# A change to a kernel

A Trainium2 kernel in raw Bass. Each change is traced through the code before it is run; then its result is given, and at the end why.

## The inputs

From the reference program:

~~~python
kernel_name = 'mk_dlrm_tower_d1_rec_r8_270b8a'
~~~

The reference program's inputs, by name, type and shape:

~~~text
dense_ctx: float32 [2048, 16]
ids: int32 [2048, 27]
tbl_0: float32 [12500, 128]
tbl_1: float32 [1250, 128]
tbl_2: float32 [1250, 128]
tbl_3: float32 [125000, 128]
tbl_4: float32 [1250, 128]
tbl_5: float32 [1000, 128]
tbl_6: float32 [12500, 128]
tbl_7: float32 [1250, 128]
tbl_8: float32 [1250, 128]
tbl_9: float32 [12500, 128]
tbl_10: float32 [1250, 128]
tbl_11: float32 [1000, 128]
tbl_12: float32 [12500, 128]
tbl_13: float32 [12500, 128]
tbl_14: float32 [1250, 128]
tbl_15: float32 [1000, 128]
tbl_16: float32 [12500, 128]
tbl_17: float32 [1000, 128]
tbl_18: float32 [1000, 128]
tbl_19: float32 [12500, 128]
tbl_20: float32 [1250, 128]
tbl_21: float32 [12500, 128]
tbl_22: float32 [1250, 128]
tbl_23: float32 [1250, 128]
tbl_24: float32 [1000, 128]
tbl_25: float32 [1000, 128]
tbl_26: float32 [1000, 128]
W_top1: float32 [367, 512]
b_top1: float32 [512]
W_top2: float32 [512, 256]
b_top2: float32 [256]
W_top3: float32 [256, 1]
~~~

## The kernel

This version passes the check below.

~~~python
import numpy as np
SAMPLES, DIM, FEATURES, DENSE = 2048, 128, 27, 16
TILE = 128
TILES = SAMPLES // TILE
UNIT_TILES = 2
UNIT = UNIT_TILES * TILE
UNITS = SAMPLES // UNIT
GROUPS, GROUP = 4, 32
HALF = GROUP // 2
PICKED_ROWS = {5: 1000, 11: 1000, 15: 1000, 17: 1000, 18: 1000, 24: 1000, 25: 1000, 26: 1000, 1: 1250, 2: 1250}
PICKED = list(PICKED_ROWS)
LAST_IN = range(1, UNITS)
GATHERED = [f for f in range(FEATURES) if f not in PICKED]
NP, NG = len(PICKED), len(GATHERED)
ORDER = GATHERED + PICKED[::-1]
CHUNKS = [-(-PICKED_ROWS[f] // 128) for f in PICKED]
FIRST = [sum(CHUNKS[:k]) for k in range(NP)]
ALL = sum(CHUNKS)
PICKS = [(u, k) for u in range(UNITS) for k in range(NP) if k < NP - 1 or u in LAST_IN]
BUNCHES = 2
BUNCH = max(CHUNKS) // BUNCHES
BUNCHES_IN_ALL = BUNCHES * len(PICKS)
FIRST_PICK = [sum(1 for v, _ in PICKS if v < u) for u in range(UNITS + 1)]
RING = 3
ID_SLOTS = 4
RAW = 4
LAST_SPLIT_AT = 30
SLOTS = 10
SKIPPED = 5
RUNS = 4
RUN = HALF * 2 // RUNS
SLOTS_BEFORE_LAST_RUN = 6
def bunches_in(n):
    u = n // UNIT_TILES + 1
    if u >= UNITS:
        return (0,) * SLOTS
    both = BUNCHES * (FIRST_PICK[u + 1] - FIRST_PICK[u])
    mine = both // 2 if n % UNIT_TILES else both - both // 2
    return tuple(int(slot != SKIPPED or mine == SLOTS) for slot in range(SLOTS))
SHIFTS = (FEATURES - 1) // 2
WRAPPED = FEATURES + SHIFTS
PARTS = 3
ANCHORS = FEATURES // PARTS
PAIRS = ANCHORS * SHIFTS
DENSE_IN = [11, 5, 0]
PART_ROWS = [PAIRS + d for d in DENSE_IN]
H1, H2 = 512, 256
H1C, H2C = H1 // 128, H2 // 128
MLP = H1C + H2C + 1
PER_BANK = 4
NB = -(-(NG + 1) // PER_BANK)
def gathered_in(n):
    return GATHERED if n // UNIT_TILES in LAST_IN else GATHERED + PICKED[-1:]
def bank_of(n, j):
    return j * PER_BANK, min(PER_BANK, len(gathered_in(n)) - j * PER_BANK)
def gathers_until(n, j):
    return sum(bank_of(m, j)[1] for m in range(n % 2, n + 1, 2))
TRIPS = [(2 * u, 2 * u + 2) for u in range(UNITS - 1)] + [(TILES - 2, TILES - 1), (TILES - 1, TILES)]
WHOLE = UNITS - 1
ROTATING = WHOLE - 1
ZT_TILES = 4
def results_in(n):
    u = n // 2 - 1
    if n % 2:
        return [(u, 2), (u, 3)] * (u >= 0) + [("pairs", n - 1)] + [(u, 4), (u, 5)] * (u >= 0)
    return [(u - 1, 6)] * (u >= 1) + [("pairs", n - 1)] * (n < TILES - 2) + [(u, 0), (u, 1)] * (n < TILES - 2)
RESULTS = [result for n in range(1, TILES - 1) for result in results_in(n)]
def first_layer_rows():
    rows = []
    dense = FEATURES * (FEATURES - 1) // 2
    for part in range(PARTS):
        for i in range(part * ANCHORS, (part + 1) * ANCHORS):
            for k in range(1, SHIFTS + 1):
                a, b = sorted((ORDER[i], ORDER[(i + k) % FEATURES]))
                rows.append(b * (b - 1) // 2 + a)
        rows += range(dense, dense + DENSE_IN[part])
        dense += DENSE_IN[part]
        rows += [-1] * (128 - PART_ROWS[part])
    return np.array(rows)
def row_numbers():
    return np.concatenate([n * np.arange(128)[:, None] + np.arange(n)[None, :] for n in CHUNKS], axis=1)
def build(nc, ids, picked_ids, tables, picked_tables, denseT, w1, b1, w2, b2, w3, ident_in, row_of_in, zeros_in, out):
    from contextlib import ExitStack
    import concourse.bass as bass
    from concourse import mybir
    from concourse.alu_op_type import AluOpType as ALU
    F32, F32R, I32, U32 = mybir.dt.float32, mybir.dt.float32r, mybir.dt.int32, mybir.dt.uint32
    ACT = mybir.ActivationFunctionType
    ctx = ExitStack()
    with ctx:
        def sb(name, shape, dt=F32):
            return ctx.enter_context(nc.sbuf_tensor(name, shape, dt))
        def pb(name, banks=1):
            return ctx.enter_context(nc.psum_tensor(name, [128, 512] if banks == 1 else [128, banks, 512], F32))
        def sem(name):
            return ctx.enter_context(nc.semaphore(name))
        ident = sb("ident", [128, 128])
        row_of = sb("row_of", [128, ALL])
        index = sb("index", [128, TILES, FEATURES], I32)
        ids_of = sb("ids_of", [128, ID_SLOTS, UNIT], I32)
        rows = sb("rows", [128, 2, NG + 1, DIM])
        hi = sb("hi", [128, ALL * DIM], F32R)
        lo = sb("lo", [128, ALL * DIM], F32R)
        onehot = sb("onehot", [128, RING, BUNCH, UNIT], F32R)
        pickedT = sb("pickedT", [128, 2, NP, UNIT])
        eT = sb("eT", [128, 2, TILE, FEATURES])
        pairs = sb("pairs", [128, WRAPPED, GROUP])
        packed = sb("packed", [128, FEATURES, SHIFTS])
        zT = sb("zT", [128, PARTS, ZT_TILES * TILE])
        w1s = sb("w1s", [128, PARTS, H1])
        w2s = sb("w2s", [128, H1C, H2])
        w3s = sb("w3s", [128, H2C])
        b1s = sb("b1s", [128, H1C])
        b2s = sb("b2s", [128, H2C])
        h1 = sb("h1", [128, H1C, UNIT])
        h2 = sb("h2", [128, H2C, UNIT])
        ys = sb("ys", [1, 2, UNIT])
        turned = pb("turned")
        dots = pb("dots", 2)
        pick = [pb(f"pick{k}") for k in range(2)]
        layer = [pb(f"layer{k}") for k in range(2)]
        numbers = pb("numbers")
        index_loaded = [sem("index_loaded_0"), sem("index_loaded_1"), sem("index_loaded_rest")]
        gathered = [[sem(f"gathered{k}_{j}") for j in range(NB)] for k in range(2)]
        ident_loaded, row_of_loaded, numbers_ready = sem("ident_loaded"), sem("row_of_loaded"), sem("numbers_ready")
        weights_loaded = sem("weights_loaded")
        table_loaded = [sem(f"table_loaded{k}") for k in range(NP)]
        ids_loaded = [sem(f"ids_loaded{k}") for k in range(ID_SLOTS)]
        hi_split, lo_split = sem("hi_split"), sem("lo_split")
        dots_cleared = sem("dots_cleared")
        turned_filled, turned_copied = sem("turned_filled"), sem("turned_copied")
        onehot_ready, onehot_used = sem("onehot_ready"), sem("onehot_used")
        pick_copied, picked_placed = sem("pick_copied"), sem("picked_placed")
        dots_filled, dots_regrouped = sem("dots_filled"), sem("dots_regrouped")
        pairs_packed = sem("pairs_packed")
        zturn_filled, zT_copied = sem("zturn_filled"), sem("zT_copied")
        dense_loaded = [sem(f"dense_loaded{k}") for k in range(2)]
        layer_filled, layer_copied = sem("layer_filled"), sem("layer_copied")
        y_stored = [sem(f"y_stored{k}") for k in range(2)]
        raw_halves = [pickedT[:, 1, :, :].rearrange("p f b -> p (f b)"), eT[:, 1, :, :].rearrange("p b f -> p (b f)")]
        def raw_of(k):
            if k == NP - 1:
                return zT[:, :, :].rearrange("p a b -> p (a b)")[:, 0:CHUNKS[k] * DIM]
            half, at = raw_halves[k % RAW // 2], k % 2 * max(CHUNKS) * DIM
            return half[:, at:at + CHUNKS[k] * DIM]
        def chunks_of(k):
            return slice(FIRST[k] * DIM, (FIRST[k] + CHUNKS[k]) * DIM)
        def bunch(i):
            (u, k), part = PICKS[i // BUNCHES], i % BUNCHES
            n = CHUNKS[k] // BUNCHES
            return u, k, range(FIRST[k] + part * n, FIRST[k] + (part + 1) * n)
        def zT_columns(trip):
            t0, t1 = TRIPS[trip]
            return slice(t0 % ZT_TILES * TILE, (t0 % ZT_TILES + t1 - t0) * TILE)
        def turned_bank(n, j):
            return pick[1] if n >= TILES - 2 and (NB * (n - TILES + 2) + j) % 2 else turned
        def layer_place(trip, m):
            t0, t1 = TRIPS[trip]
            bank = (layer[RESULTS.index((trip, m)) % 2] if trip < ROTATING
                    else [layer[0], layer[1], pick[0]][(MLP * (trip - ROTATING) + m) % 3])
            return bank, (t1 - t0) * TILE
        def pairs_bank(n):
            return layer[RESULTS.index(("pairs", n)) % 2] if n < TILES - 3 else numbers
        all_tables = tables | {PICKED[-1]: picked_tables[-1].rearrange("p (c d) -> (p c) d", d=DIM)}
        block = ctx.enter_context(nc.Block())
        @block.gpsimd
        def _(pool):
            for n in range(TILES):
                if n < 3:
                    pool.wait_ge(index_loaded[n], 16)
                for a, f in enumerate(gathered_in(n)):
                    if n >= 2 and a % PER_BANK == 0:
                        pool.wait_ge(turned_filled, NB * (n - 2) + a // PER_BANK + 1)
                    pool.indirect_dma_start(
                        rows[:, n % 2, a, :], None, all_tables[f],
                        bass.IndirectOffsetOnAxis(ap=index[:, n, f:f + 1].bitcast(U32), axis=0),
                    ).then_inc(gathered[n % 2][a // PER_BANK], 16)
        @block.sync
        def _(sp):
            by_tile = ids.rearrange("(n p) f -> p n f", p=TILE)
            def load_ids(i):
                u, k = PICKS[i]
                if i >= ID_SLOTS:
                    sp.wait_ge(onehot_ready, BUNCHES * (i - ID_SLOTS + 1))
                sp.dma_start(ids_of[:, i % ID_SLOTS, :],
                             picked_ids[k:k + 1, u * UNIT:(u + 1) * UNIT].partition_broadcast(128)
                             .rearrange("p o b -> p (o b)")).then_inc(ids_loaded[i % ID_SLOTS], 16)
            def load_dense(u):
                if u >= 2:
                    sp.wait_ge(layer_filled, MLP * (u - 2) + H1C)
                at = 0
                for part, d in enumerate(DENSE_IN):
                    if d:
                        sp.dma_start(zT[PAIRS:PAIRS + d, part, u % 2 * UNIT:(u % 2 + 1) * UNIT],
                                     denseT[at:at + d, u * UNIT:(u + 1) * UNIT]).then_inc(dense_loaded[u % 2], 16)
                        at += d
            def store_y(trip):
                t0, t1 = TRIPS[trip]
                sp.wait_ge(layer_copied, MLP * (trip + 1))
                sp.dma_start(out[t0 * TILE:t1 * TILE, :].rearrange("b o -> o b"),
                             ys[:, trip % 2, 0:(t1 - t0) * TILE]).then_inc(y_stored[trip % 2], 16)
            sp.dma_start(index[:, 0, :], by_tile[:, 0, :]).then_inc(index_loaded[0], 16)
            load_ids(0)
            load_ids(1)
            sp.dma_start(index[:, 1, :], by_tile[:, 1, :]).then_inc(index_loaded[1], 16)
            for k in range(2, NP):
                if k < ID_SLOTS:
                    load_ids(k)
                elif k > ID_SLOTS:
                    load_ids(k - 1)
                if RAW <= k < NP - 1:
                    sp.wait_ge(lo_split, k - RAW + 1)
                sp.dma_start(raw_of(k), picked_tables[k]).then_inc(table_loaded[k], 16)
                if k == RAW - 1:
                    sp.dma_start(index[:, 2:TILES, :], by_tile[:, 2:TILES, :]).then_inc(index_loaded[2], 16)
            load_ids(NP - 1)
            sp.dma_start(w1s[:, :, :], w1.rearrange("(a r) n -> r a n", a=PARTS)).then_inc(weights_loaded, 16)
            sp.dma_start(w2s[:, :, :], w2.rearrange("(c p) n -> p c n", p=128)).then_inc(weights_loaded, 16)
            sp.dma_start(w3s[:, :], w3).then_inc(weights_loaded, 16)
            sp.dma_start(b1s[:, :], b1).then_inc(weights_loaded, 16)
            sp.dma_start(b2s[:, :], b2).then_inc(weights_loaded, 16)
            for i in range(NP, len(PICKS)):
                if BUNCHES * (i - ID_SLOTS + 1) == LAST_SPLIT_AT - BUNCHES:
                    sp.wait_ge(lo_split, NP)
                    for part in range(1, PARTS):
                        r = PART_ROWS[part]
                        sp.dma_start(zT[r:128, part, :], zeros_in[0:128 - r, :]).then_inc(weights_loaded, 16)
                    load_dense(0)
                    load_dense(1)
                load_ids(i)
                u, k = PICKS[i]
                if k == NP // 2 and u >= 3:
                    store_y(u - 3)
                    load_dense(u - 1)
            load_dense(UNITS - 1)
            for trip in range(UNITS - 3, len(TRIPS)):
                store_y(trip)
            for k in range(2):
                sp.wait_ge(y_stored[k], 16 * len(range(k, len(TRIPS), 2)))
        @block.scalar
        def _(act):
            act.dma_start(row_of[:, :], row_of_in).then_inc(row_of_loaded, 16)
            act.dma_start(raw_of(0), picked_tables[0]).then_inc(table_loaded[0], 16)
            act.dma_start(raw_of(1), picked_tables[1]).then_inc(table_loaded[1], 16)
            act.dma_start(ident[:, :], ident_in).then_inc(ident_loaded, 16)
            def split_high(k):
                act.wait_ge(table_loaded[k], 16)
                nc.scalar.copy(hi[:, chunks_of(k)], raw_of(k)).then_inc(hi_split, 1)
            def copy_turned(n, j):
                if j == 0 and n >= 2:
                    act.wait_ge(dots_filled, RUNS * (n - 1))
                if j == 0 and n == 1:
                    act.wait_ge(lo_split, NP - 1)
                act.wait_ge(turned_filled, NB * n + j + 1)
                a, fs = bank_of(n, j)
                nc.scalar.copy(eT[:, n % 2, :, a:a + fs],
                               turned_bank(n, j)[:, 0:fs * TILE].rearrange("p (f b) -> p b f", f=fs))\
                  .then_inc(turned_copied, 1)
            picks_seen = [0]
            def copy_picks(count):
                for i in range(picks_seen[0], picks_seen[0] + count):
                    u, k, _ = bunch(i)
                    if i % BUNCHES == BUNCHES - 1:
                        if u >= 2 and k == 0:
                            act.wait_ge(picked_placed, 2 * UNIT_TILES * (u - 1))
                        act.wait_ge(onehot_used, i + 1)
                        nc.scalar.copy(pickedT[:, u % 2, NP - 1 - k, :], pick[i // BUNCHES % 2][:, 0:UNIT])\
                          .then_inc(pick_copied, 1)
                picks_seen[0] += count
            def place_picked(n, part):
                u, t = n // UNIT_TILES, n % UNIT_TILES
                if n >= 2 and part == 0:
                    act.wait_ge(dots_filled, RUNS * (n - 1))
                if part == 0:
                    act.wait_ge(pick_copied, FIRST_PICK[u + 1])
                at, to = ((0 if u in LAST_IN else 1), NP // 2) if part == 0 else (NP // 2, NP)
                nc.scalar.copy(eT[:, n % 2, :, NG + at:NG + to],
                               pickedT[:, u % 2, at:to, t * TILE:(t + 1) * TILE].rearrange("p f b -> p b f"))\
                  .then_inc(picked_placed, 1)
            def pack(n):
                act.wait_ge(dots_regrouped, n + 1)
                if n >= 1:
                    act.wait_ge(zturn_filled, n)
                flat = pairs[:, :, :].rearrange("p j i -> p (j i)")
                by_anchor = bass.AP(flat.tensor, flat.offset + GROUP,
                                    [list(flat.ap[0]), [GROUP + 1, FEATURES], [GROUP, SHIFTS]])
                nc.scalar.copy(packed[:, :, :], by_anchor).then_inc(pairs_packed, 1)
            def copy_zT(n):
                act.wait_ge(zturn_filled, n + 1)
                if n >= ZT_TILES:
                    act.wait_ge(layer_filled, MLP * (n // 2 - 2) + H1C)
                if n == 0:
                    act.wait_ge(lo_split, NP)
                at = n % ZT_TILES * TILE
                nc.scalar.copy(zT[0:PAIRS, :, at:at + TILE],
                               pairs_bank(n)[0:PAIRS, 0:PARTS * TILE].rearrange("p (a b) -> p a b", a=PARTS))\
                  .then_inc(zT_copied, 1)
            def copy_layer(trip, m):
                if trip == 0 and m == 0:
                    act.wait_ge(weights_loaded, 16 * (PARTS + 4))
                act.wait_ge(layer_filled, MLP * trip + m + 1)
                bank, n = layer_place(trip, m)
                if m < H1C:
                    op = nc.scalar.activation(h1[:, m, 0:n], bank[:, 0:n], ACT.Relu, bias=b1s[:, m:m + 1])
                elif m < H1C + H2C:
                    op = nc.scalar.activation(h2[:, m - H1C, 0:n], bank[:, 0:n], ACT.Relu,
                                              bias=b2s[:, m - H1C:m - H1C + 1])
                else:
                    if trip >= 2:
                        act.wait_ge(y_stored[trip % 2], 16 * (trip // 2))
                    op = nc.scalar.copy(ys[:, trip % 2, 0:n], bank[0:1, 0:n])
                op.then_inc(layer_copied, 1)
            act.wait_ge(row_of_loaded, 16)
            nc.scalar.copy(numbers[:, 0:ALL], row_of[:, :]).then_inc(numbers_ready, 1)
            split_high(0)
            split_high(1)
            for k in range(FIRST_PICK[1]):
                if k + 2 < NP:
                    split_high(k + 2)
                copy_picks(BUNCHES)
            for j in range(NB):
                copy_turned(0, j)
                copy_picks(bunches_in(0)[2 * j])
                copy_picks(bunches_in(0)[2 * j + 1])
                if j == 2:
                    place_picked(0, 0)
                elif j == 3:
                    place_picked(0, 1)
            for n in range(1, TILES - 2):
                u, b = n // 2 - 1, bunches_in(n)
                copy_turned(n, 0)
                copy_picks(b[0])
                copy_picks(b[1])
                copy_turned(n, 1)
                place_picked(n, 0)
                if u >= 0 and n % 2:
                    copy_layer(u, 2)
                    copy_layer(u, 3)
                elif u >= 1:
                    copy_layer(u - 1, 6)
                copy_picks(b[2])
                copy_picks(b[3])
                copy_turned(n, 2)
                place_picked(n, 1)
                copy_picks(b[4])
                copy_picks(b[5])
                copy_turned(n, 3)
                copy_picks(b[6])
                pack(n - 1)
                copy_picks(b[7])
                copy_picks(b[8])
                copy_zT(n - 1)
                copy_turned(n, 4)
                copy_picks(b[9])
                if u >= 0:
                    copy_layer(u, 4 if n % 2 else 0)
                    copy_layer(u, 5 if n % 2 else 1)
            n, u = TILES - 2, ROTATING
            copy_turned(n, 0)
            place_picked(n, 0)
            copy_turned(n, 1)
            place_picked(n, 1)
            copy_turned(n, 2)
            copy_layer(u - 1, 6)
            copy_turned(n, 3)
            copy_turned(n, 4)
            pack(n - 1)
            copy_zT(n - 1)
            copy_layer(u, 0)
            place_picked(n + 1, 0)
            copy_layer(u, 1)
            copy_turned(n + 1, 0)
            copy_layer(u, 2)
            pack(n)
            copy_layer(u, 3)
            copy_zT(n)
            copy_turned(n + 1, 1)
            copy_layer(u, 4)
            copy_layer(u, 5)
            place_picked(n + 1, 1)
            copy_turned(n + 1, 2)
            copy_layer(u, 6)
            copy_layer(WHOLE, 0)
            copy_layer(WHOLE, 1)
            copy_layer(WHOLE, 2)
            copy_turned(n + 1, 3)
            copy_layer(WHOLE, 3)
            copy_turned(n + 1, 4)
            copy_layer(WHOLE, 4)
            copy_layer(WHOLE, 5)
            pack(n + 1)
            copy_zT(n + 1)
            for m in range(6, MLP):
                copy_layer(WHOLE, m)
            for m in range(MLP):
                copy_layer(WHOLE + 1, m)
        @block.vector
        def _(dve):
            nc.vector.memset(dots[:, :, :], 0.0).then_inc(dots_cleared, 1)
            dve.wait_ge(numbers_ready, 1)
            def one_hots(i):
                u, k, chunks = bunch(i)
                n, at = len(chunks), i // BUNCHES
                if i % BUNCHES == 0:
                    dve.wait_ge(ids_loaded[at % ID_SLOTS], 16 * (at // ID_SLOTS + 1))
                if i >= RING:
                    dve.wait_ge(onehot_used, i - RING + 1)
                nc.vector.tensor_tensor(
                    onehot[:, i % RING, 0:n, :],
                    ids_of[:, at % ID_SLOTS, :].unsqueeze(1).to_broadcast([128, n, UNIT]),
                    numbers[:, chunks.start:chunks.stop].unsqueeze(2).to_broadcast([128, n, UNIT]),
                    ALU.is_equal).then_inc(onehot_ready, 1)
            def split_low(k):
                dve.wait_ge(hi_split, k + 1)
                part = chunks_of(k)
                nc.vector.tensor_tensor(lo[:, part], raw_of(k), hi[:, part].bitcast(F32),
                                        ALU.subtract).then_inc(lo_split, 1)
            def regroup(n):
                dve.wait_ge(dots_filled, RUNS * (n + 1))
                if n >= 1:
                    dve.wait_ge(pairs_packed, n)
                by_pair = dots[:, :, 0:HALF * FEATURES].rearrange("p h (q j) -> p j h q", q=HALF)
                nc.vector.transpose(pairs[:, 0:FEATURES, :].rearrange("p j (h q) -> p j h q", h=2), by_pair)
                nc.vector.transpose(pairs[:, FEATURES:WRAPPED, :].rearrange("p j (h q) -> p j h q", h=2),
                                    by_pair[:, 0:SHIFTS, :, :]).then_inc(dots_regrouped, 1)
            at = 0
            for k in range(FIRST_PICK[1]):
                for part in range(BUNCHES):
                    one_hots(at)
                    at += 1
                split_low(k)
            used = BUNCHES * FIRST_PICK[1]
            for n in range(TILES):
                used += sum(bunches_in(n))
                more = sum(bunches_in(n + 1)[0:SLOTS_BEFORE_LAST_RUN]) if n + 1 < TILES else 0
                while at < min(used + more + RING, BUNCHES_IN_ALL):
                    if at == LAST_SPLIT_AT:
                        split_low(NP - 1)
                    one_hots(at)
                    at += 1
                regroup(n)
        @block.tensor
        def _(pe):
            def turn_rows(n, j):
                pe.wait_ge(gathered[n % 2][j], 16 * gathers_until(n, j))
                if turned_bank(n, j) is pick[1]:
                    pe.wait_ge(pick_copied, len(PICKS))
                if n >= TILES - 2 and NB * n + j - 1 > NB * (TILES - 2):
                    pe.wait_ge(turned_copied, NB * n + j - 1)
                elif NB * n + j >= 1:
                    pe.wait_ge(turned_copied, min(NB * n + j, NB * (TILES - 2)))
                for c in range(bank_of(n, j)[1]):
                    op = nc.tensor.transpose(turned_bank(n, j)[:, c * TILE:(c + 1) * TILE],
                                             rows[:, n % 2, j * PER_BANK + c, :], ident[:, :])
                op.then_inc(turned_filled, 1)
            picks_done = [0]
            def picks(count):
                for i in range(picks_done[0], picks_done[0] + count):
                    u, k, chunks = bunch(i)
                    at = i // BUNCHES
                    bank = pick[at % 2]
                    if i % BUNCHES == 0 and at >= 2:
                        pe.wait_ge(pick_copied, at - 1)
                    if u <= 1 and i % BUNCHES == 0:
                        pe.wait_ge(lo_split, k + 1)
                    pe.wait_ge(onehot_ready, i + 1)
                    for c, chunk in enumerate(chunks):
                        part = slice(chunk * DIM, (chunk + 1) * DIM)
                        first = chunk == FIRST[k]
                        last = chunk == FIRST[k] + CHUNKS[k] - 1
                        nc.tensor.matmul(bank[:, 0:UNIT], hi[:, part], onehot[:, i % RING, c, :], start=first, stop=False)
                        op = nc.tensor.matmul(bank[:, 0:UNIT], lo[:, part], onehot[:, i % RING, c, :], start=False, stop=last)
                    op.then_inc(onehot_used, 1)
                picks_done[0] += count
            def dot_products(n, run):
                if run == 0:
                    pe.wait_ge(turned_copied, NB * (n + 1))
                    pe.wait_ge(picked_placed, 2 * (n + 1))
                    if n == 0:
                        pe.wait_ge(dots_cleared, 1)
                    else:
                        pe.wait_ge(dots_regrouped, n)
                h, first = run * RUN // HALF, run * RUN % HALF
                for q in range(first, first + RUN):
                    for g in range(GROUPS):
                        b = g * GROUP + h * HALF + q
                        op = nc.tensor.matmul(dots[g * 32:g * 32 + FEATURES, h, q * FEATURES:(q + 1) * FEATURES],
                                              eT[:, n % 2, b, :], eT[:, n % 2, b, :], start=True, stop=True,
                                              tile_position=(0, 32 * g))
                op.then_inc(dots_filled, 1)
            def wait_bank(result):
                e = RESULTS.index(result)
                if e >= 2:
                    kind, at = RESULTS[e - 2]
                    if kind == "pairs":
                        pe.wait_ge(zT_copied, at + 1)
                    else:
                        pe.wait_ge(layer_copied, MLP * kind + at + 1)
            def turn_pairs(n):
                pe.wait_ge(pairs_packed, n + 1)
                if n >= 1:
                    pe.wait_ge(zT_copied, n)
                if pairs_bank(n) is numbers:
                    pe.wait_ge(onehot_ready, BUNCHES_IN_ALL)
                else:
                    wait_bank(("pairs", n))
                for part in range(PARTS):
                    src = packed[:, part * ANCHORS:(part + 1) * ANCHORS, :].rearrange("p i k -> p (i k)")
                    op = nc.tensor.transpose(pairs_bank(n)[0:PAIRS, part * TILE:(part + 1) * TILE], src, ident[:, :])
                op.then_inc(zturn_filled, 1)
            def stay_busy(count, j):
                pe.wait_ge(turned_copied, NB * (TILES - 1) + j + 1)
                for _ in range(count):
                    nc.tensor.transpose(turned[:, 0:TILE], ident[:, :], ident[:, :])
            def dense_layer(trip, m):
                t0, t1 = TRIPS[trip]
                if trip == 0 and m == 0:
                    pe.wait_ge(weights_loaded, 16 * (PARTS + 4))
                if m == 0:
                    pe.wait_ge(zT_copied, t1)
                    pe.wait_ge(dense_loaded[min(trip, WHOLE) % 2], 32 * (min(trip, WHOLE) // 2 + 1))
                bank, n = layer_place(trip, m)
                result = MLP * trip + m
                if trip < ROTATING:
                    wait_bank((trip, m))
                else:
                    pe.wait_ge(layer_copied, max(result - 2, MLP * ROTATING))
                    if result == MLP * ROTATING:
                        pe.wait_ge(pick_copied, len(PICKS))
                cols = zT_columns(trip)
                if m < H1C:
                    terms = [(w1s[:, p, m * 128:(m + 1) * 128], zT[:, p, cols]) for p in range(PARTS)]
                elif m < H1C + H2C:
                    a = (m - H1C) * 128
                    terms = [(w2s[:, c, a:a + 128], h1[:, c, 0:n]) for c in range(H1C)]
                else:
                    terms = [(w3s[:, c:c + 1], h2[:, c, 0:n]) for c in range(H2C)]
                to = bank[0:128 if m < MLP - 1 else 1, 0:n]
                before = 0 if m < H1C + H2C else H1C
                for i, (w, x) in enumerate(terms):
                    if m >= H1C:
                        pe.wait_ge(layer_copied, MLP * trip + before + i + 1)
                    op = nc.tensor.matmul(to, w, x, start=i == 0, stop=i == len(terms) - 1)
                op.then_inc(layer_filled, 1)
            pe.wait_ge(ident_loaded, 16)
            for k in range(FIRST_PICK[1]):
                picks(BUNCHES)
            for j in range(NB):
                turn_rows(0, j)
                picks(bunches_in(0)[2 * j])
                picks(bunches_in(0)[2 * j + 1])
            for n in range(1, TILES - 2):
                u, b = n // 2 - 1, bunches_in(n)
                dot_products(n - 1, 0)
                turn_rows(n, 0)
                picks(b[0])
                picks(b[1])
                dot_products(n - 1, 1)
                turn_rows(n, 1)
                if u >= 0 and n % 2:
                    dense_layer(u, 2)
                    dense_layer(u, 3)
                elif u >= 1:
                    dense_layer(u - 1, 6)
                picks(b[2])
                picks(b[3])
                dot_products(n - 1, 2)
                turn_rows(n, 2)
                picks(b[4])
                picks(b[5])
                dot_products(n - 1, 3)
                turn_rows(n, 3)
                picks(b[6])
                picks(b[7])
                picks(b[8])
                turn_pairs(n - 1)
                turn_rows(n, 4)
                picks(b[9])
                if u >= 0:
                    dense_layer(u, 4 if n % 2 else 0)
                    dense_layer(u, 5 if n % 2 else 1)
            n, u = TILES - 2, ROTATING
            dot_products(n - 1, 0)
            turn_rows(n, 0)
            dot_products(n - 1, 1)
            turn_rows(n, 1)
            dot_products(n - 1, 2)
            turn_rows(n, 2)
            dot_products(n - 1, 3)
            dense_layer(u - 1, 6)
            turn_rows(n, 3)
            turn_rows(n, 4)
            dot_products(n, 0)
            turn_pairs(n - 1)
            dot_products(n, 1)
            dense_layer(u, 0)
            dot_products(n, 2)
            dense_layer(u, 1)
            dot_products(n, 3)
            turn_rows(n + 1, 0)
            dense_layer(u, 2)
            dense_layer(u, 3)
            turn_pairs(n)
            turn_rows(n + 1, 1)
            dense_layer(u, 4)
            dense_layer(u, 5)
            turn_rows(n + 1, 2)
            dense_layer(u, 6)
            dense_layer(WHOLE, 0)
            dense_layer(WHOLE, 1)
            dense_layer(WHOLE, 2)
            stay_busy(8, 1)
            turn_rows(n + 1, 3)
            dense_layer(WHOLE, 3)
            turn_rows(n + 1, 4)
            dot_products(n + 1, 0)
            dot_products(n + 1, 1)
            dense_layer(WHOLE, 4)
            dot_products(n + 1, 2)
            dot_products(n + 1, 3)
            dense_layer(WHOLE, 5)
            stay_busy(10, 3)
            turn_pairs(n + 1)
            dense_layer(WHOLE, 6)
            for m in range(MLP):
                dense_layer(WHOLE + 1, m)
def kernel(**inputs):
    import concourse.bacc as bacc
    from concourse import mybir
    from concourse.bass_utils import run_bass_kernel_spmd
    nc = bacc.Bacc("TRN2", target_bir_lowering=False, num_devices=1)
    ids = np.ascontiguousarray(inputs["ids"])
    w1 = np.asarray(inputs["W_top1"])
    w1 = np.concatenate([w1, np.zeros((1, H1), w1.dtype)])
    arrays = {
        "ids": ids,
        "picked_ids": np.ascontiguousarray(ids.T[PICKED]),
        "denseT": np.ascontiguousarray(np.asarray(inputs["dense_ctx"]).T),
        "w1": np.ascontiguousarray(w1[first_layer_rows()]),
        "b1": np.ascontiguousarray(np.asarray(inputs["b_top1"]).reshape(H1C, 128).T),
        "w2": np.ascontiguousarray(inputs["W_top2"]),
        "b2": np.ascontiguousarray(np.asarray(inputs["b_top2"]).reshape(H2C, 128).T),
        "w3": np.ascontiguousarray(np.asarray(inputs["W_top3"]).reshape(H2C, 128).T),
        "ident_in": np.eye(128, dtype=np.float32),
        "row_of_in": row_numbers().astype(np.float32),
        "zeros_in": np.zeros((128 - PAIRS, ZT_TILES * TILE), np.float32),
    }
    for f in GATHERED:
        arrays[f"tbl_{f}"] = np.ascontiguousarray(inputs[f"tbl_{f}"])
    for f, n in zip(PICKED, CHUNKS):
        padded = np.zeros((128 * n, DIM), np.float32)
        padded[:PICKED_ROWS[f]] = np.asarray(inputs[f"tbl_{f}"])
        arrays[f"picked_{f}"] = padded.reshape(128, n * DIM)
    aps = {n: nc.dram_tensor(f"in_{n}", a.shape, mybir.dt.from_np(a.dtype), kind="ExternalInput").ap()
           for n, a in arrays.items()}
    tables = {f: aps.pop(f"tbl_{f}") for f in GATHERED}
    picked_tables = [aps.pop(f"picked_{f}") for f in PICKED]
    out = nc.dram_tensor("out_y", [SAMPLES, 1], mybir.dt.float32, kind="ExternalOutput").ap()
    build(nc, tables=tables, picked_tables=picked_tables, out=out, **aps)
    result = run_bass_kernel_spmd(nc, [{f"in_{n}": a for n, a in arrays.items()}], core_ids=[0])
    return result.results[0]["out_y"]
~~~

## The check

Each version is built for the chip and then run in the instruction-level simulator with its race detector on. The run must end, and the outputs must be finite and agree with the reference within bounds. A version can fail by a data race, a semaphore race, a deadlock, NaN or inf, wrong values, a read of memory that it has not written, or a refusal by the build. The simulator fills memory that was never written with NaN and refuses most reads of bytes that still belong to an earlier tile.

## Change 1, to the kernel above

~~~diff
--- before.py
+++ after.py
@@ -136,6 +136,11 @@
         zturn_filled, zT_copied = sem("zturn_filled"), sem("zT_copied")
         dense_loaded = [sem(f"dense_loaded{k}") for k in range(2)]
         layer_filled, layer_copied = sem("layer_filled"), sem("layer_copied")
+        anchors_regrouped, last_turned, last_filled = sem("anchors_regrouped"), sem("last_turned"), sem("last_filled")
+        packed_by_act, packed_by_dve = sem("packed_by_act"), sem("packed_by_dve")
+        placed_by_act, placed_by_dve = sem("placed_by_act"), sem("placed_by_dve")
+        hidden_by_act, hidden_by_dve = sem("hidden_by_act"), sem("hidden_by_dve")
+        last_y_copied = sem("last_y_copied")
         y_stored = [sem(f"y_stored{k}") for k in range(2)]
         raw_halves = [pickedT[:, 1, :, :].rearrange("p f b -> p (f b)"), eT[:, 1, :, :].rearrange("p b f -> p (b f)")]
         def raw_of(k):
@@ -157,8 +162,20 @@
         def layer_place(trip, m):
             t0, t1 = TRIPS[trip]
             bank = (layer[RESULTS.index((trip, m)) % 2] if trip < ROTATING
+                    else turned if (trip, m) == (WHOLE, MLP - 1)
                     else [layer[0], layer[1], pick[0]][(MLP * (trip - ROTATING) + m) % 3])
             return bank, (t1 - t0) * TILE
+        LAST = TILES - 1
+        last_hidden1 = [b[:, 0:TILE] for b in (layer[1], pick[0], pick[1], layer[0])]
+        last_hidden2 = [dots[:, 1, 0:TILE], numbers[:, 0:TILE]]
+        last_y = dots[0:1, 0, 0:TILE]
+        def anchors(part):
+            flat = pairs[:, :, :].rearrange("p j i -> p (j i)")
+            return bass.AP(flat.tensor, flat.offset + GROUP + part * ANCHORS * (GROUP + 1),
+                           [list(flat.ap[0]), [GROUP + 1, ANCHORS], [GROUP, SHIFTS]])
+        def last_pairs(part):
+            bank = [numbers[:, 0:TILE], turned[:, 0:TILE], dots[:, 0, 0:TILE]][part]
+            return bank[0:PAIRS, :], zT[0:PAIRS, part, zT_columns(WHOLE + 1)]
         def pairs_bank(n):
             return layer[RESULTS.index(("pairs", n)) % 2] if n < TILES - 3 else numbers
         all_tables = tables | {PICKED[-1]: picked_tables[-1].rearrange("p (c d) -> (p c) d", d=DIM)}
@@ -196,7 +213,10 @@
                         at += d
             def store_y(trip):
                 t0, t1 = TRIPS[trip]
-                sp.wait_ge(layer_copied, MLP * (trip + 1))
+                if trip == WHOLE + 1:
+                    sp.wait_ge(last_y_copied, 1)
+                else:
+                    sp.wait_ge(layer_copied, MLP * (trip + 1))
                 sp.dma_start(out[t0 * TILE:t1 * TILE, :].rearrange("b o -> o b"),
                              ys[:, trip % 2, 0:(t1 - t0) * TILE]).then_inc(y_stored[trip % 2], 16)
             sp.dma_start(index[:, 0, :], by_tile[:, 0, :]).then_inc(index_loaded[0], 16)
@@ -387,13 +407,24 @@
             copy_layer(WHOLE, 3)
             copy_turned(n + 1, 4)
             copy_layer(WHOLE, 4)
+            act.wait_ge(anchors_regrouped, 1)
+            act.wait_ge(zturn_filled, LAST)
+            nc.scalar.copy(packed[:, 0:ANCHORS, :], anchors(0)).then_inc(packed_by_act, 1)
+            act.wait_ge(dots_regrouped, LAST + 1)
+            nc.scalar.copy(packed[:, 2 * ANCHORS:FEATURES, :], anchors(2)).then_inc(packed_by_act, 1)
             copy_layer(WHOLE, 5)
-            pack(n + 1)
-            copy_zT(n + 1)
-            for m in range(6, MLP):
-                copy_layer(WHOLE, m)
-            for m in range(MLP):
-                copy_layer(WHOLE + 1, m)
+            act.wait_ge(last_turned, 3)
+            act.wait_ge(layer_filled, MLP * (LAST // 2 - 2) + H1C)
+            from_pairs, to = last_pairs(2)
+            nc.scalar.copy(to, from_pairs).then_inc(placed_by_act, 1)
+            for m in range(0, H1C, 2):
+                act.wait_ge(last_filled, m + 1)
+                nc.scalar.activation(h1[:, m, 0:TILE], last_hidden1[m], ACT.Relu,
+                                     bias=b1s[:, m:m + 1]).then_inc(hidden_by_act, 1)
+            act.wait_ge(last_filled, H1C + 1)
+            act.wait_ge(layer_filled, MLP * (WHOLE + 1))
+            nc.scalar.activation(h2[:, 0, 0:TILE], last_hidden2[0], ACT.Relu, bias=b2s[:, 0:1]).then_inc(hidden_by_act, 1)
+            copy_layer(WHOLE, 6)
         @block.vector
         def _(dve):
             nc.vector.memset(dots[:, :, :], 0.0).then_inc(dots_cleared, 1)
@@ -420,7 +451,9 @@
                 if n >= 1:
                     dve.wait_ge(pairs_packed, n)
                 by_pair = dots[:, :, 0:HALF * FEATURES].rearrange("p h (q j) -> p j h q", q=HALF)
-                nc.vector.transpose(pairs[:, 0:FEATURES, :].rearrange("p j (h q) -> p j h q", h=2), by_pair)
+                op = nc.vector.transpose(pairs[:, 0:FEATURES, :].rearrange("p j (h q) -> p j h q", h=2), by_pair)
+                if n == LAST:
+                    op.then_inc(anchors_regrouped, 1)
                 nc.vector.transpose(pairs[:, FEATURES:WRAPPED, :].rearrange("p j (h q) -> p j h q", h=2),
                                     by_pair[:, 0:SHIFTS, :, :]).then_inc(dots_regrouped, 1)
             at = 0
@@ -439,6 +472,26 @@
                     one_hots(at)
                     at += 1
                 regroup(n)
+            dve.wait_ge(zturn_filled, LAST)
+            dve.wait_ge(dots_regrouped, LAST + 1)
+            nc.vector.tensor_copy(packed[:, ANCHORS:2 * ANCHORS, :], anchors(1)).then_inc(packed_by_dve, 1)
+            dve.wait_ge(layer_filled, MLP * (LAST // 2 - 2) + H1C)
+            for part in range(2):
+                dve.wait_ge(last_turned, part + 1)
+                from_pairs, to = last_pairs(part)
+                nc.vector.tensor_copy(to, from_pairs).then_inc(placed_by_dve, 1)
+            dve.wait_ge(layer_filled, MLP * WHOLE + H1C + H2C)
+            for m in range(1, H1C, 2):
+                dve.wait_ge(last_filled, m + 1)
+                nc.vector.tensor_scalar(h1[:, m, 0:TILE], last_hidden1[m], b1s[:, m:m + 1], 0.0,
+                                        ALU.add, ALU.max).then_inc(hidden_by_dve, 1)
+            dve.wait_ge(last_filled, H1C + H2C)
+            dve.wait_ge(layer_filled, MLP * (WHOLE + 1))
+            nc.vector.tensor_scalar(h2[:, 1, 0:TILE], last_hidden2[1], b2s[:, 1:2], 0.0,
+                                    ALU.add, ALU.max).then_inc(hidden_by_dve, 1)
+            dve.wait_ge(last_filled, MLP)
+            dve.wait_ge(y_stored[(WHOLE + 1) % 2], 16 * ((WHOLE + 1) // 2))
+            nc.vector.tensor_copy(ys[:, (WHOLE + 1) % 2, 0:TILE], last_y).then_inc(last_y_copied, 1)
         @block.tensor
         def _(pe):
             def turn_rows(n, j):
@@ -619,11 +672,46 @@
             dot_products(n + 1, 2)
             dot_products(n + 1, 3)
             dense_layer(WHOLE, 5)
-            stay_busy(10, 3)
-            turn_pairs(n + 1)
+            stay_busy(8, 3)
+            pe.wait_ge(zT_copied, LAST)
+            for part in range(PARTS):
+                if part == 1:
+                    pe.wait_ge(packed_by_dve, 1)
+                else:
+                    pe.wait_ge(packed_by_act, part // 2 + 1)
+                src = packed[:, part * ANCHORS:(part + 1) * ANCHORS, :].rearrange("p i k -> p (i k)")
+                nc.tensor.transpose(last_pairs(part)[0], src, ident[:, :]).then_inc(last_turned, 1)
+            for part in range(PARTS):
+                if part < 2:
+                    pe.wait_ge(placed_by_dve, part + 1)
+                else:
+                    pe.wait_ge(placed_by_act, 1)
+                for m in range(H1C):
+                    if part == 0 and m == H1C - 1:
+                        pe.wait_ge(layer_copied, MLP * WHOLE + H1C + H2C)
+                    op = nc.tensor.matmul(last_hidden1[m], w1s[:, part, m * 128:(m + 1) * 128],
+                                          zT[:, part, zT_columns(WHOLE + 1)], start=part == 0, stop=part == PARTS - 1)
+                    if part == PARTS - 1:
+                        op.then_inc(last_filled, 1)
+            for c in range(H1C):
+                if c % 2:
+                    pe.wait_ge(hidden_by_dve, c // 2 + 1)
+                else:
+                    pe.wait_ge(hidden_by_act, c // 2 + 1)
+                for m in range(H2C):
+                    op = nc.tensor.matmul(last_hidden2[m], w2s[:, c, m * 128:(m + 1) * 128], h1[:, c, 0:TILE],
+                                          start=c == 0, stop=c == H1C - 1)
+                    if c == H1C - 1:
+                        op.then_inc(last_filled, 1)
             dense_layer(WHOLE, 6)
-            for m in range(MLP):
-                dense_layer(WHOLE + 1, m)
+            pe.wait_ge(layer_copied, MLP * (WHOLE + 1))
+            for c in range(H2C):
+                if c % 2:
+                    pe.wait_ge(hidden_by_dve, (H1C + H2C) // 2)
+                else:
+                    pe.wait_ge(hidden_by_act, (H1C + H2C) // 2)
+                op = nc.tensor.matmul(last_y, w3s[:, c:c + 1], h2[:, c, 0:TILE], start=c == 0, stop=c == H2C - 1)
+            op.then_inc(last_filled, 1)
 def kernel(**inputs):
     import concourse.bacc as bacc
     from concourse import mybir
~~~

### Trace

1. The diff, hunk by hunk:
 - Nine new semaphores.
 - `layer_place`: (7, 6) moves to `turned`. `LAST` = 15, `last_hidden1`, `last_hidden2`, `last_y`, `anchors`, `last_pairs` are new names over `pairs`, `zT` and existing banks.
 - `store_y(8)` waits `last_y_copied`.
 - ACT tail: two packs, one placement, three activations, then `copy_layer(WHOLE, 6)`.
 - `regroup`: the first transpose of tile 15 increments `anchors_regrouped`.
 - DVE tail: one pack, two placements, three bias-and-relu ops, the y copy.
 - PE tail: three transposes, 12 + 8 + 2 matmuls around `dense_layer(WHOLE, 6)`, and `stay_busy(8, 3)`.

2. Constants: WHOLE = 7, MLP = 7, H1C = 4, H2C = 2, PAIRS = 9 * 13 = 117. TRIPS[7] = (14, 15) and TRIPS[8] = (15, 16). About fifty semaphores existed (3 + 10 + 10 + 4 and singles), so nine more stay below the 256 on the core, of which some are reserved. No SBUF or PSUM tensor is added.

3. Pack addresses. `anchors(part)` reads row a + 1 + k, column a, with a = 9 * part + i and k up to 12. Part 0 reaches row 8 + 13 = 21, which is below 27, so only the first transpose of `regroup(15)` is needed. Its flat extent ends at 32 + 264 + 384 = 680, short of 864 where the second transpose begins writing. So `anchors_regrouped` suffices. Part 1 reaches row 30 and part 2 row 39, inside WRAPPED = 40; both wait `dots_regrouped` 16. DVE reading its own transposes needs a semaphore by the vector page, and `dve.wait_ge(dots_regrouped, LAST + 1)` supplies it.

4. Does anybody still read `packed` when it is rewritten? `turn_pairs(14)` is the last reader and brings `zturn_filled` to 15. Both engines wait `zturn_filled` LAST. The three slices 0:9, 9:18, 18:27 are disjoint.

5. Bank history for the three transposes. `numbers`: last held pairs of tile 14, read by `copy_zT(14)`; `pe.wait_ge(zT_copied, LAST)` is 15 copies, closing it. `turned`: turn (15, 3) has index 8, so it was in `turned`; dot products of tile 15 waited `turned_copied` 80. The busy transposes are PE's own writes. `dots` bank 0: `regroup(15)` reads it; part 2 waits `packed_by_act` 2, which follows ACT's wait for `dots_regrouped` 16. Source [128, 117], output [117, 128]: legal.

6. Placement. `zT_columns(8)` is 15 % 4 = 3, columns 384:512, the same as the old `at`. The old reader is trip 5 (tiles 10, 11); its first layer ends at `layer_filled` 7 * 5 + 4 = 39, and the new wait is 7 * (7 - 2) + 4 = 39 on both engines. Rows 117 and up: dense unit 7 sits in columns 256:512 and was awaited at 128 by `dense_layer(7, 0)`; the zero rows were awaited through `weights_loaded`. All 128 contraction rows are written.

7. First-layer banks. Rotation for trip 7 starts at 7 % 3 = 1: m = 0..5 take layer1, pick0, layer0, layer1, pick0, layer0.
 - `last_hidden1[0]` = layer1, last used by (7, 3): `dense_layer(7, 4)` waited `layer_copied` 53.
 - [1] = pick0, last used by (7, 4), whose copy is count 54. No PE wait for 54 precedes this matmul; is the bank free?
 - [2] = pick1, last turn (15, 4), covered by `turned_copied` 80.
 - [3] = layer0, used by (7, 5): wait 7 * 7 + 6 = 55 at m = 3.

8. Following pick0. ACT issues `copy_layer(WHOLE, 4)` and then the first pack with `packed_by_act`. PE waits for that before the first transpose. ACT's queue is strict FIFO by the PSUM page, and its increments are attached to completing instructions; queue issue order alone would not prove completion. There is a further link: the second pack follows too, with `packed_by_act` 2 awaited before part 2. This is the weakest link, resting on ACT completing in order.

9. Accumulation groups: four first-layer groups are open at once in four different banks, and the second-layer pair uses `dots` bank 1 and `numbers`. No `start` clears another group's bits. `numbers` is free because PE waited `placed_by_dve` 1. `dots` bank 1 was last read by `regroup(15)`, already awaited.

10. `dense_layer(7, 6)` now writes `turned`. Its prior reader is DVE's part-1 placement, covered by `placed_by_dve` 2. `copy_layer(7, 6)` reads through the same `layer_place`. `last_y` is `dots` bank 0, whose part-2 values ACT read before `placed_by_act` 1. An ACT read there against a PE write there is thereby excluded.

11. Same-bank concurrency elsewhere. ACT reads layer1 after `last_filled` 1 while PE writes pick0, and so on: always another bank. ACT's read of `dots` bank 1 waits `last_filled` 5 and `layer_filled` 56, so PE's write of `numbers` is over by then; DVE reads `numbers` only at 6. The final two matmuls write `dots` bank 0 while nobody reads it; DVE waits 7, and the increments are 4 + 2 + 1 = 7.

12. h1 and h2. Old h1 readers are (7, 4) and (7, 5), both before `last_filled` 1; DVE also waits `layer_filled` 55. Old h2 reader is (7, 6), and both writers wait `layer_filled` 56. PE waits c = 0, 1, 2, 3 on act 1, dve 1, act 2, dve 2; then h2 at (4 + 2) // 2 = 3 on each, the third increment on each engine. Correct.

13. DVE reads `b1s` and `b2s` with no wait of its own on `weights_loaded`. PE waited 112 before its first layer, and DVE waits `layer_filled` afterward, so the loads are ordered transitively. `tensor_scalar` with a [P, 1] fp32 pointer and immediate 0.0, add then max, is relu(x + b); PSUM input and SBUF output are legal for DVE.

14. Deadlock check. ACT after (7, 4) waits on `regroup(15)`, which needs `dots_filled` 64. PE gives that before `dense_layer(7, 5)`, which needs only `layer_copied` 53. PE then waits packs. ACT does pack 0, pack 2, copy (7, 5), and only then waits `last_turned` 3. PE at m = 3 needs 55, already done. ACT's h2 waits `layer_filled` 56; PE's (7, 6) needs 55, so no cycle. ACT then copies (7, 6), giving 56, which PE awaits before y.

15. Removed work: `pairs_packed`, `zturn_filled` and `zT_copied` stop at 15, `layer_copied` at 56. No remaining wait asks more: `store_y(7)` asks 56 and `store_y(8)` uses the new semaphore. DVE writes `ys` slot 0 after `y_stored[0]` 64 (trips 0, 2, 4, 6); the final waits are 80 and 64, matching five and four stores. Each new semaphore has one incrementing engine, so no count can be met by a foreign increment.

16. No fault was found. The riskiest access is PE's write of pick0 for `last_hidden1[1]`, closed by `pe.wait_ge(packed_by_act, part // 2 + 1)` following ACT's copy of (7, 4). The sums are the same, merely split across engines, so values should agree. The forecast is that the version passes.

Verdict before the run: it passes the check (chance of passing: 88 in 100).

### Result

The version passed the check.

## Why change 1 passed

A near version failed with a data race:

~~~text
PsumBankConflict: PSUM bank conflict (core 0): PE WRITE(numbers) and the earlier DVE READ(numbers) both use PSUM bank 7, partitions 0-31, and nothing orders them: the earlier instruction is DVE instruction #203 and engine PE is only synchronized with DVE instructions through #202.
Prior Instruction I-2302 : DVE TensorCopy wait:S[last_turned]>=1 out=[dt.float32@zT_set+384:[[1536, 117], [1, 128]]] in=[dt.float32@numbers_set:[[512, 117], [1, 128]]]  update:S[placed_by_dve]++1
[cut]
~~~

From that version to this one:

~~~diff
--- before.py
+++ after.py
@@ -168,6 +168,6 @@
         LAST = TILES - 1
         last_hidden1 = [b[:, 0:TILE] for b in (layer[1], pick[0], pick[1], layer[0])]
-        last_hidden2 = [dots[:, half, 0:TILE] for half in range(2)]
-        last_y = turned[0:1, 0:TILE]
+        last_hidden2 = [dots[:, 1, 0:TILE], numbers[:, 0:TILE]]
+        last_y = dots[0:1, 0, 0:TILE]
         def anchors(part):
             flat = pairs[:, :, :].rearrange("p j i -> p (j i)")
@@ -175,5 +175,6 @@
                            [list(flat.ap[0]), [GROUP + 1, ANCHORS], [GROUP, SHIFTS]])
         def last_pairs(part):
-            return numbers[0:PAIRS, part * TILE:(part + 1) * TILE], zT[0:PAIRS, part, zT_columns(WHOLE + 1)]
+            bank = [numbers[:, 0:TILE], turned[:, 0:TILE], dots[:, 0, 0:TILE]][part]
+            return bank[0:PAIRS, :], zT[0:PAIRS, part, zT_columns(WHOLE + 1)]
         def pairs_bank(n):
             return layer[RESULTS.index(("pairs", n)) % 2] if n < TILES - 3 else numbers
~~~

The easiest place to break is the tail where PE transposes three parts back to back while DVE and ACT copy finished parts out. Before part 1, PE waits only `packed_by_dve` 1 for DVE. That covers the pack, not the DVE copy of part 0, which starts at `last_turned` 1. Nothing orders that copy against the next transposes.

The line that keeps it right is `bank = [numbers[:, 0:TILE], turned[:, 0:TILE], dots[:, 0, 0:TILE]][part]`: each part has its own bank.

In the near version `last_pairs` returned `numbers[0:PAIRS, part * TILE:(part + 1) * TILE]`. Its message names the DVE TensorCopy from `numbers` (#203), updating `placed_by_dve`, with PE synchronized only through #202. The PE side is cut; it is likely the part 1 transpose, since #202 fits the DVE pack.

The rule is in the message and on the PSUM page: two engines conflict by bank and 32-partition quadrant, so disjoint columns do not help.

Reuse is closed too. `numbers` is rewritten after `placed_by_dve` 1, `turned` after `placed_by_dve` 2, and `dots` bank 0 after `placed_by_act` 1. A chip run of either version: not run; the page reports error 1004 and wrong reads for such collisions.

The trace in hindsight. The forecast was right. Steps 5, 9, 10 and 11 carried it: they place the parts in `numbers`, `turned` and `dots` bank 0 and check each reuse. No step says outright that the DVE copy of part 0 may run beside the part 1 transpose, which is the hazard the near version met. Steps 1 and 2 are false: "Nine new semaphores" and "nine more"; the diff creates ten (three, two, two, two and one), on top of 51. In step 8 the doubt over `pick[0]` is settled in the simulator by the pass: PE's wait on `packed_by_act` stands for ACT's earlier copy of (7, 4).

To carry over. When one PSUM result is cut into parts that one engine writes while another drains them, check that each write goes to a different bank or 32-partition quadrant from every drain that it is not ordered after, not merely to different columns.
